# A change to a kernel

A Trainium2 kernel in Tile for eight cores. Each change is traced through the code before it is run; then its result is given, and at the end why.

## The inputs

From the reference program:

~~~python
kernel_name = 'mk_pixart_resid_d1_seqx_r4_f05788'
~~~

The reference program's inputs, by name, type and shape, before any split over the cores:

~~~text
x: bfloat16 [2, 1024, 256]
cond_1024: bfloat16 [2, 256]
ctx_1024: bfloat16 [2, 154, 256]
L0_xcond_q_mu: bfloat16 [1, 1, 256]
L0_xcond_q_logsig: bfloat16 [1, 1, 256]
L0_xcond_lnkv_g: bfloat16 [256]
L0_xcond_lnkv_b: bfloat16 [256]
L0_xcond_lnq_g: bfloat16 [256]
L0_xcond_lnq_b: bfloat16 [256]
L0_xcond_lnm_g: bfloat16 [256]
L0_xcond_lnm_b: bfloat16 [256]
L0_xcond_lnp_g: bfloat16 [256]
L0_xcond_lnp_b: bfloat16 [256]
L0_xcond_wk: bfloat16 [256, 256]
L0_xcond_bk: bfloat16 [256]
L0_xcond_wv: bfloat16 [256, 256]
L0_xcond_bv: bfloat16 [256]
L0_xcond_wq: bfloat16 [256, 256]
L0_xcond_bq: bfloat16 [256]
L0_xcond_wu: bfloat16 [256, 256]
L0_xcond_bu: bfloat16 [256]
L0_xcond_w1: bfloat16 [256, 256]
L0_xcond_b1: bfloat16 [256]
L0_xcond_w2: bfloat16 [256, 256]
L0_xcond_b2: bfloat16 [256]
L0_ffn_gate_w: bfloat16 [32, 256]
L0_ffn_gate_bias: bfloat16 [32]
L0_ffn_w_gate: bfloat16 [32, 128, 256]
L0_ffn_w_up: bfloat16 [32, 128, 256]
L0_ffn_w_down: bfloat16 [32, 256, 128]
L0_ffn_sh_gate: bfloat16 [256, 256]
L0_ffn_sh_up: bfloat16 [256, 256]
L0_ffn_sh_down: bfloat16 [256, 256]
~~~

## The kernel

This version passes the check below.

~~~python
import numpy as np
import concourse.bass as bass
from concourse import mybir
from concourse.masks import make_identity
BF = mybir.dt.bfloat16
F32 = mybir.dt.float32
FR = mybir.dt.float32r
AF = mybir.ActivationFunctionType
OP = mybir.AluOpType
AX = mybir.AxisListType
ALL = [list(range(8))]
NP = 77
LNEXP, GELU = "natural_log_exp_and_others", "gelu_and_others"
def input_shard_spec():
    e = ("core_a", "core_b", "hbm")
    return {
        "x": ("core_a", ("core_b", "hbm"), None),
        "cond_1024": ("core_a", None),
        "ctx_1024": ("core_a", None, None),
        "L0_ffn_w_gate": (e, None, None),
        "L0_ffn_w_up": (e, None, None),
        "L0_ffn_w_down": (e, None, None),
    }
def kernel(tc, ins, outs):
    nc = tc.nc
    V, A, G, T, S = nc.vector, nc.scalar, nc.gpsimd, nc.tensor, nc.sync
    out = outs[0]
    X = lambda n: ins["L0_xcond_" + n].ap()
    W = lambda n: ins["L0_ffn_" + n].ap()
    with tc.sbuf_pool(name="per", bufs=1) as P, tc.sbuf_pool(name="wk", bufs=2) as K, \
            tc.psum_pool(name="ps", bufs=2) as Q:
        every = [P.tile([128, 8, 768], BF, name=f"every{e}") for e in range(4)]
        stx = [P.tile([128, 8, 4], F32, name=f"stx{t}") for t in range(3)]
        yall = [P.tile([128, 8, 256], BF, name=f"yall{j}") for j in range(2)]
        with tc.collective(replica_groups=ALL, sems=9,
                           shared_outs=[t[:] for t in every + stx + yall]) as cc:
            ET = mybir.EngineType
            with tc.manual_schedule(engines={ET.Activation}):
                with tc.manual_schedule(engines={ET.PE, ET.DVE}):
                    r = body(tc, nc, V, A, G, T, S, ins, out, X, W, P, K, Q, every, stx, yall, cc)
                ffn(tc, nc, V, A, G, T, S, out, P, K, every, yall, cc, *r)
def body(tc, nc, V, A, G, T, S, ins, out, X, W, P, K, Q, every, stx, yall, cc):
    pid = V.partition_id()
    off = nc.s_assert_le((pid >> 2) << 2, 4)
    def bank(tag, shape, dt=F32):
        return Q.tile(shape, dt, tag=tag, name=tag)
    raw = {}
    def vec(eng, t, i, n):
        eng.dma_start(out=t[i:i + 1, :], in_=X(n).unsqueeze(0))
    def mat(eng, name, src):
        t = P.tile([128, 2, 256], BF, name="raw_" + name)
        eng.dma_start(out=t[:], in_=src.rearrange("(c p) j -> p c j", p=128))
        raw[name] = t
    def bcast(eng, name, src):
        t = P.tile([128, src.shape[-1]], BF, name="bc_" + name)
        eng.dma_start(out=t[:], in_=src.partition_broadcast(128))
        return t
    ctx = P.tile([NP, 2, 256], BF, name="ctx")
    S.dma_start(out=ctx[:], in_=ins["ctx_1024"].ap()[0].rearrange("(p j) d -> p j d", j=2))
    x = P.tile([128, 2, 256], BF, name="x")
    A.dma_start(out=x[:], in_=ins["x"].ap()[0].rearrange("(p j) d -> p j d", j=2))
    VN = [["lnkv_g", "lnkv_b"], ["bk", "bv"], ["lnm_g", "lnm_b", "b1"]]
    vecs = [P.tile([len(v), 256], BF, name=f"vecs{i}") for i, v in enumerate(VN)]
    for i, n in enumerate(VN[0]):
        vec(S, vecs[0], i, n)
    ls_b = bcast(S, "ls", X("q_logsig")[0, 0])
    mat(S, "wk", X("wk"))
    mat(S, "wq", X("wq"))
    mu_b = bcast(S, "mu", X("q_mu")[0, 0])
    for i, n in enumerate(VN[1]):
        vec(S, vecs[1], i, n)
    lq_b = bcast(S, "lq", X("lnq_g"))
    mat(S, "wv", X("wv"))
    mat(S, "wu", X("wu"))
    idf = P.tile([128, 128], F32, name="idf")
    make_identity(nc, idf[:])
    for i, n in enumerate(VN[2]):
        vec(G, vecs[2], i, n)
    rows = P.tile([1, 3, 256], BF, name="rows")
    G.dma_start(out=rows[:, 0], in_=X("bu").unsqueeze(0))
    G.dma_start(out=rows[:, 1], in_=X("b2").unsqueeze(0))
    G.dma_start(out=rows[:, 2], in_=ins["cond_1024"].ap())
    mat(S, "w1", X("w1"))
    mat(S, "w2", X("w2"))
    wnat = P.tile([128, 4, 768], BF, name="wnat")
    S.dma_start(out=wnat[:, :, 0:256], in_=W("w_gate").rearrange("e i h -> i e h"))
    S.dma_start(out=wnat[:, :, 256:512], in_=W("w_up").rearrange("e i h -> i e h"))
    for c in range(2):
        S.dma_start(
            out=wnat[:, :, 512 + c * 128:640 + c * 128],
            in_=W("w_down")[:, c * 128:(c + 1) * 128, :].rearrange("e h i -> h e i"))
    gp_b = bcast(S, "gp", X("lnp_g"))
    bp_b = bcast(S, "bp", X("lnp_b"))
    gwn = P.tile([32, 256], BF, name="gwn")
    S.dma_start(out=gwn[:], in_=W("gate_w"))
    gb_b = bcast(S, "gb", W("gate_bias"))
    mat(S, "shg", W("sh_gate"))
    mat(S, "shu", W("sh_up"))
    mat(S, "shd", W("sh_down"))
    A.preload_act_table_set(LNEXP)
    one77 = P.tile([128, 128], F32, name="one77")
    V.memset(one77[:], 1.0)
    onesr = P.tile([1, 128], FR, name="onesr")
    V.tensor_copy(out=onesr[:], in_=one77[:1])
    eps77 = P.tile([NP, 128], FR, name="eps77")
    V.tensor_scalar(out=eps77[:], in0=one77[:NP], scalar1=1e-8, scalar2=None, op0=OP.mult)
    mean_r = P.tile([128, 128], FR, name="mean_r")
    V.tensor_scalar(out=mean_r[:], in0=one77[:], scalar1=1.0 / 256, scalar2=None, op0=OP.mult)
    mhalf = P.tile([128, 1], F32, name="mhalf")
    V.memset(mhalf[:], -0.5)
    epst = P.tile([128, 1], F32, name="epst")
    V.memset(epst[:], 1e-5)
    stl = [P.tile([128, 4], F32, name=f"st{t}") for t in range(3)]
    for t in stl:
        V.memset(t[:], 0.0)
    VU = P.tile([NP, 2, 258], FR, name="VU")
    for m in range(2):
        V.tensor_copy(out=VU[:, m, 256:258], in_=one77[:NP, 0:2])
    idb = P.tile([128, 128], BF, name="idb")
    V.tensor_copy(out=idb[:], in_=idf[:])
    tie = P.tile([128, 32], F32, name="tie")
    G.iota(tie[:], pattern=[[1, 32]], base=0, channel_multiplier=0, allow_small_or_imprecise_dtypes=True)
    G.tensor_scalar(out=tie[:], in0=tie[:], scalar1=-1e-30, scalar2=None, op0=OP.mult)
    def rsq(src, np_, name, scale=1.0):
        n = src.shape[1]
        l = K.tile([128, n], F32, name=name + "l")
        r = K.tile([128, n], F32, name=name + "r")
        A.activation(out=l[:np_], in_=src, func=AF.Ln, bias=epst[:np_], scale=scale)
        A.activation(out=r[:np_], in_=l[:np_], func=AF.Exp, scale=-0.5)
        return r
    def bn(s, np_, name):
        st = K.tile([128, 6], F32, name=name + "st")
        V.bn_stats(out=st[:np_], in_=s)
        return st
    def agg(st, np_, name):
        mv = K.tile([128, 2], F32, name=name + "mv")
        V.bn_aggr(out=mv[:np_], in_=st[:np_])
        return mv
    def mstat(s, name):
        return agg(bn(s, 128, name), 128, name)
    J = range(2)
    cst = [bn(ctx[:, j], NP, f"lc{j}") for j in J]
    cmv = [agg(cst[j], NP, f"lc{j}") for j in J]
    cr_ = [rsq(cmv[j][:NP, 1:2], NP, f"lc{j}") for j in J]
    E_b = P.tile([128, 256], F32, name="E_b")
    A.activation(out=E_b[:], in_=ls_b[:], func=AF.Exp)
    xst = [bn(x[:, j], 128, f"lx{j}") for j in J]
    zc = [P.tile([NP, 256], F32, name=f"zc{j}") for j in J]
    for j in J:
        V.tensor_scalar(out=zc[j][:], in0=ctx[:, j], scalar1=cmv[j][:NP, 0:1], scalar2=cr_[j][:NP],
                        op0=OP.subtract, op1=OP.mult)
    xmv = [agg(xst[j], 128, f"lx{j}") for j in J]
    xr = [rsq(xmv[j][:, 1:2], 128, f"lx{j}") for j in J]
    wr = {}
    def conv(name):
        t = P.tile([128, 2, 256], FR, name="r_" + name)
        A.copy(out=t[:], in_=raw[name][:])
        wr[name] = t
    vcol = [P.tile([128, 2, len(v)], F32, name=f"vcol{i}") for i, v in enumerate(VN)]
    def columns(i):
        n = len(VN[i])
        vps = bank("O", [128, 2, 4], BF)
        for c in range(2):
            T.transpose(vps[:, c, 0:n], vecs[i][:, c * 128:(c + 1) * 128], idb[:n, :n])
        V.tensor_copy(out=vcol[i][:], in_=vps[:, :, 0:n])
    def col(n, c):
        i = [i for i in range(3) if n in VN[i]][0]
        k = VN[i].index(n)
        return vcol[i][:, c, k:k + 1]
    columns(0)
    N2 = 2 * NP
    xps = [bank("B", [128, 2, NP]) for c in range(2)]
    for c in range(2):
        for j in J:
            T.transpose(xps[c][:, j], zc[j][:, c * 128:(c + 1) * 128], idf[:NP, :NP])
    a0 = []
    for j in J:
        a = K.tile([128, 256], F32, name=f"a{j}")
        V.scalar_tensor_tensor(out=a[:], in0=x[:, j], scalar=xmv[j][:, 0:1], in1=E_b[:], op0=OP.subtract, op1=OP.mult)
        a0.append(a)
    conv("wk")
    xinT = P.tile([128, 2, N2], FR, name="xinT")
    V.tensor_scalar(out=xinT[:, 0], in0=xps[0][:].rearrange("p j n -> p (j n)"),
                    scalar1=col("lnkv_g", 0), scalar2=col("lnkv_b", 0), op0=OP.mult, op1=OP.add)
    A.activation(out=xinT[:, 1], in_=xps[1][:].rearrange("p j n -> p (j n)"), func=AF.Identity,
                 scale=col("lnkv_g", 1), bias=col("lnkv_b", 1))
    s = [None, None]
    for j in J:
        s[j] = K.tile([128, 256], F32, name=f"s{j}")
        V.scalar_tensor_tensor(out=s[j][:], in0=a0[j][:], scalar=xr[j][:], in1=mu_b[:], op0=OP.mult, op1=OP.add)
    wqp = bank("C", [128, 2, 256], BF)
    for c in range(2):
        for d in range(2):
            T.transpose(wqp[:, c, d * 128:(d + 1) * 128], raw["wq"][:, d, c * 128:(c + 1) * 128], idb[:])
    columns(1)
    kps = [bank("O", [128, N2]) for o in range(2)]
    for o in range(2):
        for c in range(2):
            T.matmul(kps[o][:], lhsT=wr["wk"][:, c, o * 128:(o + 1) * 128], rhs=xinT[:, c],
                     start=(c == 0), stop=(c == 1))
    wqg = P.tile([128, 2, 256], F32, name="wqg")
    wqs = P.tile([128, 2], F32, name="wqs")
    wqT = P.tile([128, 2, 256], FR, name="wqT")
    for c in range(2):
        V.tensor_tensor_reduce(out=wqg[:, c], in0=wqp[:, c], in1=lq_b[:], scale=16.0, scalar=0.0,
                               op0=OP.mult, op1=OP.add, accum_out=wqs[:, c:c + 1])
    V.tensor_scalar(out=wqs[:], in0=wqs[:], scalar1=-1.0 / 256, scalar2=None, op0=OP.mult)
    for c in range(2):
        A.activation(out=wqT[:, c], in_=wqg[:, c], func=AF.Identity, bias=wqs[:, c:c + 1], scale=1.0)
    kT = P.tile([128, 2, N2], FR, name="kT")
    A.activation(out=kT[:, 0], in_=kps[0][:], func=AF.Identity, bias=col("bk", 0), scale=1.0)
    V.tensor_scalar(out=kT[:, 1], in0=kps[1][:], scalar1=col("bk", 1), scalar2=None, op0=OP.add)
    class Stage:
        pass
    def stage_a(logits):
        g = Stage()
        g.Rb = K.tile([128, 256], F32, name="Rb")
        g.sT = [K.tile([128, 2, 128], FR, name=f"sT{j}") for j in J]
        g.mvs = [mstat(s[j][:], f"lq{j}") for j in J]
        sp = [flip(bank, T, s[j], idf) for j in J]
        rr = []
        for j in J:
            A.copy(out=g.sT[j][:], in_=sp[j][:])
            rr.append(rsq(g.mvs[j][:, 1:2], 128, f"lq{j}"))
        rp = []
        logits(g, [(0, 0), (0, 1)])
        rp.append(spread(bank, T, rr[0], idf))
        logits(g, [(1, 0)])
        rp.append(spread(bank, T, rr[1], idf))
        logits(g, [(1, 1)])
        for j in J:
            A.copy(out=g.Rb[:, j * 128:(j + 1) * 128], in_=rp[j][:])
        return g
    ga = stage_a(lambda g, l: None)
    conv("wv")
    Am = P.tile([128, 2, N2], FR, name="Am")
    aps = [bank("C", [128, N2]) for o in range(2)]
    for o in range(2):
        for c in range(2):
            T.matmul(aps[o][:], lhsT=wqT[:, c, o * 128:(o + 1) * 128], rhs=kT[:, c], start=(c == 0), stop=(c == 1))
    V.tensor_copy(out=Am[:, 0], in_=aps[0][:])
    A.copy(out=Am[:, 1], in_=aps[1][:])
    def center(dst, src, np_, name, eng):
        mv = agg(bn(src, np_, name), np_, name)
        eng.tensor_scalar(out=dst, in0=src, scalar1=mv[:np_, 0:1], scalar2=None, op0=OP.subtract)
    w1g = P.tile([128, 2, 256], FR, name="w1g")
    b1p = P.tile([128, 2], F32, name="b1p")
    wuc = P.tile([128, 2, 256], FR, name="wuc")
    w2c = P.tile([128, 2, 256], FR, name="w2c")
    crow = P.tile([1, 2, 256], FR, name="crow")
    def prep_values():
        for c in range(2):
            center(wuc[:, c], raw["wu"][:, c], 128, f"wu{c}", V)
        cr = P.tile([1, 2, 256], F32, name="cr")
        V.tensor_tensor(out=cr[:, 1], in0=rows[:, 1], in1=rows[:, 2], op=OP.add)
        center(crow[:, 0], rows[:, 0], 1, "cr0", V)
        center(crow[:, 1], cr[:, 1], 1, "cr1", V)
        vT = P.tile([128, 2, N2], FR, name="vT")
        vps = [bank("C", [128, N2]) for o in range(2)]
        for o in range(2):
            for c in range(2):
                T.matmul(vps[o][:], lhsT=wr["wv"][:, c, o * 128:(o + 1) * 128], rhs=xinT[:, c],
                         start=(c == 0), stop=(c == 1))
        for o in range(2):
            A.activation(out=vT[:, o], in_=vps[o][:], func=AF.Identity, bias=col("bv", o), scale=1.0)
        for m in range(2):
            ps = bank("O", [NP, 256])
            T.matmul(ps[:], lhsT=onesr[:, :NP], rhs=crow[:, 0], start=True, stop=False)
            for c in range(2):
                T.matmul(ps[:], lhsT=vT[:, c, m * NP:(m + 1) * NP], rhs=wuc[:, c], start=False, stop=(c == 1))
            A.copy(out=VU[:, m, 0:256], in_=ps[:])
    def prep_mlp():
        for c in range(2):
            center(w2c[:, c], raw["w2"][:, c], 128, f"w2{c}", V)
        columns(2)
        w1u = P.tile([128, 2, 256], FR, name="w1u")
        for c in range(2):
            A.activation(out=w1u[:, c], in_=raw["w1"][:, c], func=AF.Copy, scale=col("lnm_g", c))
        mp = bank("O", [128, 256])
        for c in range(2):
            T.matmul(mp[:], lhsT=mean_r[:], rhs=w1u[:, c], start=(c == 0), stop=(c == 1))
        for c in range(2):
            V.tensor_tensor(out=w1g[:, c], in0=w1u[:, c], in1=mp[:], op=OP.subtract)
        lmb = P.tile([128, 2], BF, name="lmb")
        V.tensor_copy(out=lmb[:], in_=vcol[2][:, :, 1])
        bps = bank("O", [128, 2])
        for o in range(2):
            for c in range(2):
                T.matmul(bps[:, o:o + 1], lhsT=raw["w1"][:, c, o * 128:(o + 1) * 128], rhs=lmb[:, c:c + 1],
                         start=(c == 0), stop=(c == 1))
        V.tensor_tensor(out=b1p[:], in0=bps[:], in1=vcol[2][:, :, 2], op=OP.add)
    sh = P.tile([128, 3, 2, 256], BF, name="sh")
    gwT = P.tile([128, 2, 32], BF, name="gwT")
    Bx = [P.tile([128, 256], F32, name=f"Bx{j}") for j in range(2)]
    def expert_in(e):
        tp = bank("O", [128, 768], BF)
        for b in range(6):
            T.transpose(tp[:, b * 128:(b + 1) * 128], wnat[:, e, b * 128:(b + 1) * 128], idb[:])
        return tp
    def expert_out(e, tp):
        mine = P.tile([128, 768], BF, name=f"mine{e}")
        A.copy(out=mine[:], in_=tp[:])
        cc.remote_dma_broadcast_einops(every[e][:], mine[:], remote_sem=cc.sems[e], repeat="R p f -> S p R f")
        cc.wait_inc(cc.sems[e], 16, acquire=[every[e][:]])
    def shared_in(i):
        tp = bank("O", [128, 2, 256], BF)
        for c in range(2):
            for o in range(2):
                T.transpose(tp[:, c, o * 128:(o + 1) * 128], raw[["shg", "shu", "shd"][i]][:, o, c * 128:(c + 1) * 128],
                            idb[:])
        return tp
    def shared_out(i, tp):
        A.copy(out=sh[:, i], in_=tp[:])
    def gate_in():
        gps = bank("O", [128, 2, 32], BF)
        for c in range(2):
            T.transpose(gps[:, c], gwn[:, c * 128:(c + 1) * 128], idb[:32, :32])
        return gps
    def warm(n):
        ps = bank("A", [128, 512])
        for _ in range(n):
            T.matmul(ps[:], lhsT=idb[:], rhs=raw["wk"][:].rearrange("p c j -> p (c j)"), start=True, stop=True)
    def attention():
        for t in range(3):
            nms = []
            lg = [bank("B", [NP, 256]) for m in range(2)]
            def logits(g, l):
                for j, m in l:
                    for c in range(2):
                        T.matmul(lg[m][:, j * 128:(j + 1) * 128], lhsT=Am[:, c, m * NP:(m + 1) * NP],
                                 rhs=g.sT[j][:, c], start=(c == 0), stop=(c == 1))
            if t == 0:
                g, _ = ga, logits(ga, [(0, 0), (1, 0), (0, 1), (1, 1)])
            else:
                g = stage_a(logits)
            Rb, mvs = g.Rb, g.mvs
            if t == 0:
                prep_values()
            elif t == 1:
                for j in J:
                    G.tensor_tensor(out=Bx[j][:], in0=x[:, j], in1=bp_b[:], op=OP.add)
            st = stl[t]
            e = K.tile([NP, 2, 256], FR, name="e")
            ls = K.tile([NP, 2, 256], F32, name="ls")
            nm = K.tile([NP, 2], F32, name="nm")
            for m in range(2):
                V.tensor_tensor_reduce(out=ls[:, m], in0=lg[m][:], in1=Rb[:NP], scale=1.0, scalar=-3.0e38,
                                       op0=OP.mult, op1=OP.max, accum_out=nm[:, m:m + 1])
                V.tensor_scalar(out=st[:NP, m:m + 1], in0=nm[:, m:m + 1], scalar1=-1.0, scalar2=None, op0=OP.mult)
                A.activation(out=e[:, m], in_=ls[:, m], func=AF.Exp, bias=st[:NP, m:m + 1], scale=1.0,
                             accum_out=st[:NP, 2 + m:3 + m])
            cc.remote_dma_broadcast_einops(stx[t][:], st[:], remote_sem=cc.sems[4 + t], repeat="R p f -> S p R f")
            cc.wait_inc(cc.sems[4 + t], 16, acquire=[stx[t][:]])
            up = [bank("C", [128, 258]) for j in J]
            for j in J:
                for m in range(2):
                    T.matmul(up[j][:], lhsT=eps77[:], rhs=VU[:, m], start=(m == 0), stop=False)
            if t == 0:
                prep_mlp()
            ti = [expert_in(2 * t), expert_in(2 * t + 1)] if t < 2 else [shared_in(0), shared_in(1)]
            if t:
                warm(6)
            for j in J:
                n_ = K.tile([128, 1], F32, name=f"nms{j}")
                V.tensor_scalar(out=n_[:], in0=mvs[j][:, 0:1], scalar1=-1.0, scalar2=None, op0=OP.mult)
                nms.append((n_, mvs[j]))
            if t == 2:
                shared_out(0, ti[0])
            else:
                expert_out(2 * t, ti[0])
            grp = stx[t][:NP, bass.ds(off, 4), :]
            d = K.tile([NP, 2, 4], F32, name="d")
            for c in range(2):
                V.tensor_scalar(out=d[:, c], in0=grp[:, :, c], scalar1=st[:NP, c:c + 1], scalar2=-80.0,
                                op0=OP.subtract, op1=OP.max)
            w = K.tile([NP, 2, 4], F32, name="w")
            A.activation(out=w[:], in_=d[:], func=AF.Exp, scale=-1.0)
            if t == 2:
                shared_out(1, ti[1])
                t2 = shared_in(2)
                shared_out(2, t2)
                t3 = gate_in()
                A.copy(out=gwT[:], in_=t3[:])
            else:
                expert_out(2 * t + 1, ti[1])
            ws = K.tile([NP, 2, 4], F32, name="ws")
            Ss = K.tile([NP, 2], F32, name="Ss")
            for c in range(2):
                V.scalar_tensor_tensor(out=ws[:, c], in0=w[:, c], scalar=1.0, in1=grp[:, :, 2 + c],
                                       op0=OP.mult, op1=OP.mult, accum_out=Ss[:, c:c + 1])
            V.reciprocal(out=Ss[:], in_=Ss[:])
            fVU = K.tile([NP, 2, 258], FR, name="fVU")
            for m in range(2):
                V.tensor_scalar(out=fVU[:, m], in0=VU[:, m], scalar1=Ss[:, m:m + 1], scalar2=None, op0=OP.mult)
            A.preload_act_table_set(GELU)
            for j in J:
                for m in range(2):
                    T.matmul(up[j][:], lhsT=e[:, m, j * 128:(j + 1) * 128], rhs=fVU[:, m], start=False, stop=(m == 1))
            sn, np_, gT = [], [], []
            for j in J:
                rd = K.tile([128, 1], F32, name=f"rd{j}")
                V.reciprocal(out=rd[:], in_=up[j][:, 256:257])
                q = K.tile([128, 256], F32, name=f"sn{j}")
                V.scalar_tensor_tensor(out=q[:], in0=up[j][:, 0:256], scalar=rd[:], in1=s[j][:], op0=OP.mult,
                                       op1=OP.add)
                sn.append(q)
                np_.append(flip(bank, T, q, idf))
            rms = []
            warm(2)
            for j in J:
                jk = K.tile([128, 256], F32, name=f"jk{j}")
                m2 = K.tile([128, 1], F32, name=f"m2{j}")
                A.activation(out=jk[:], in_=sn[j][:], func=AF.Square, bias=nms[j][0][:], scale=1.0, accum_out=m2[:])
                v2 = K.tile([128, 1], F32, name=f"v2{j}")
                G.tensor_scalar(out=v2[:], in0=m2[:], scalar1=1.0 / 256, scalar2=1e-5, op0=OP.mult, op1=OP.add)
                rm = K.tile([128, 1], F32, name=f"rm{j}")
                G.tensor_tensor(out=rm[:], in0=v2[:], in1=mhalf[:], op=OP.pow)
                rms.append(rm)
            op = []
            nT = K.tile([128, 2, 256], FR, name="nT")
            for j in J:
                V.tensor_copy(out=nT[:, :, j * 128:(j + 1) * 128], in_=np_[j][:])
            hp = [bank("B", [128, 256]) for o in range(2)]
            rp = bank("O", [128, 2, 128])
            Rm = K.tile([128, 256], F32, name="Rm")
            for o in range(2):
                for c in range(2):
                    T.matmul(hp[o][:], lhsT=w1g[:, c, o * 128:(o + 1) * 128], rhs=nT[:, c],
                             start=(c == 0), stop=(c == 1))
                if o == 0:
                    for j in J:
                        T.transpose(rp[:, j], rms[j][:, 0:1].to_broadcast([128, 128]), idf[:])
            warm(2)
            A.copy(out=Rm[:], in_=rp[:].rearrange("p j k -> p (j k)"))
            for o in range(2):
                hh = K.tile([128, 256], F32, name="hh")
                V.tensor_tensor(out=hh[:], in0=hp[o][:], in1=Rm[:], op=OP.mult)
                gT.append(K.tile([128, 256], FR, name=f"gT{o}"))
                A.activation(out=gT[o][:], in_=hh[:], func=AF.Gelu, bias=b1p[:, o:o + 1], scale=1.0)
            for j in J:
                op.append(bank("C", [128, 256]))
                T.matmul(op[j][:], lhsT=onesr[:], rhs=crow[:, 1], start=True, stop=False)
            A.preload_act_table_set(LNEXP)
            s3, mv3, r3, a = [], [], [], []
            for c in range(2):
                for j in J:
                    T.matmul(op[j][:], lhsT=gT[c][:, j * 128:(j + 1) * 128], rhs=w2c[:, c], start=False, stop=(c == 1))
            warm(7)
            for j in J:
                s3.append(K.tile([128, 256], F32, name=f"s3{j}"))
                V.scalar_tensor_tensor(out=s3[j][:], in0=sn[j][:], scalar=nms[j][1][:, 0:1], in1=op[j][:],
                                       op0=OP.subtract, op1=OP.add)
                a.append(K.tile([128, 256], F32, name=f"a{j}"))
                G.tensor_tensor(out=a[j][:], in0=s3[j][:], in1=gp_b[:], op=OP.mult)
            mv3.append(mstat(s3[0][:], "lp0"))
            m3 = K.tile([128, 1], F32, name="m3")
            jk = K.tile([128, 256], F32, name="jk1")
            A.activation(out=jk[:], in_=s3[1][:], func=AF.Square, accum_out=m3[:])
            r3.append(rsq(mv3[0][:, 1:2], 128, "lp0"))
            r3.append(rsq(m3[:], 128, "lp1", scale=1.0 / 256))
            for j in J:
                s[j] = K.tile([128, 256], F32, name=f"s{j}")
                V.scalar_tensor_tensor(out=s[j][:], in0=a[j][:], scalar=r3[j][:], in1=(bp_b if t < 2 else Bx[j])[:],
                                       op0=OP.mult, op1=OP.add)
    attention()
    return s, idf, idb, gb_b, tie, sh, gwT, rsq, agg, bn, bank
def ffn(tc, nc, V, A, G, T, S, out, P, K, every, yall, cc, s, idf, idb, gb_b, tie, sh, gwT, rsq, agg, bn, bank):
    J = range(2)
    x2 = s
    hTs, combs, hs = [], [], []
    for j in J:
        mv = agg(bn(x2[j][:], 128, f"lh{j}"), 128, f"lh{j}")
        r = rsq(mv[:, 1:2], 128, f"lh{j}")
        h = K.tile([128, 256], F32, name=f"z{j}")
        V.tensor_scalar(out=h[:], in0=x2[j][:], scalar1=mv[:, 0:1], scalar2=r[:], op0=OP.subtract, op1=OP.mult)
        hs.append(h)
    for j, h in enumerate(hs):
        tp = bank("A", [128, 2, 128])
        for c in range(2):
            T.transpose(tp[:, c], h[:, c * 128:(c + 1) * 128], idf[:])
        hi = P.tile([128, 2, 128], BF, name=f"hi{j}")
        lo = P.tile([128, 2, 128], BF, name=f"lo{j}")
        A.copy(out=hi[:], in_=tp[:])
        V.tensor_tensor(out=lo[:], in0=tp[:], in1=hi[:], op=OP.subtract)
        hTs.append((hi, lo))
    A.preload_act_table(AF.Silu)
    for j in J:
        rl = bank("B", [128, 32])
        for i, a in enumerate(hTs[j]):
            for c in range(2):
                T.matmul(rl[:], lhsT=a[:, c], rhs=gwT[:, c], start=(i + c == 0), stop=(i + c == 2))
        combs.append(route(K, P, V, A, rl, gb_b, tie, j))
    for j in J:
        hT, cb = hTs[j][0], combs[j]
        o = bank("O", [128, 256])
        gps = bank("A", [128, 2, 128])
        ups = bank("B", [128, 2, 128])
        for w_, ps in ((0, gps), (1, ups)):
            for q in range(2):
                for c in range(2):
                    T.matmul(ps[:, q], lhsT=sh[:, w_, c, q * 128:(q + 1) * 128], rhs=hT[:, c],
                             start=(c == 0), stop=(c == 1))
        sg = K.tile([128, 2, 128], BF, name="ssg")
        A.activation(out=sg[:], in_=gps[:], func=AF.Silu)
        ac = K.tile([128, 2, 128], BF, name="sac")
        V.tensor_tensor(out=ac[:], in0=ups[:], in1=sg[:], op=OP.mult)
        for q in range(2):
            T.matmul(o[:], lhsT=ac[:, q], rhs=sh[:, 2, q], start=(q == 0), stop=False)
        for b in range(8):
            ex = [(el, r) for el in range(4) for r in range(8)][b * 4:b * 4 + 4]
            cps = bank("C", [128, 4, 128])
            gps = bank("A", [128, 4, 128])
            ups = bank("B", [128, 4, 128])
            for k, (el, r) in enumerate(ex):
                ee = r * 4 + el
                T.matmul(cps[:, k], lhsT=cb[:, ee:ee + 1].to_broadcast([128, 128]), rhs=idb[:],
                         start=True, stop=True)
            for ps, base in ((ups, 256), (gps, 0)):
                for k, (el, r) in enumerate(ex):
                    for c in range(2):
                        T.matmul(ps[:, k], lhsT=every[el][:, r, base + c * 128:base + (c + 1) * 128],
                                 rhs=hT[:, c], start=(c == 0), stop=(c == 1))
            sg = K.tile([128, 4, 128], BF, name="sg")
            cs = K.tile([128, 4, 128], BF, name="cs")
            uc = K.tile([128, 4, 128], BF, name="uc")
            ac = K.tile([128, 4, 128], BF, name="ac")
            A.copy(out=cs[:], in_=cps[:])
            V.tensor_tensor(out=uc[:], in0=ups[:], in1=cs[:], op=OP.mult)
            A.activation(out=sg[:], in_=gps[:], func=AF.Silu)
            V.tensor_tensor(out=ac[:], in0=uc[:], in1=sg[:], op=OP.mult)
            for k, (el, r) in enumerate(ex):
                T.matmul(o[:], lhsT=ac[:, k], rhs=every[el][:, r, 512:768], start=False, stop=(b == 7 and k == 3))
        y = P.tile([128, 256], BF, name=f"y{j}")
        V.tensor_tensor(out=y[:], in0=o[:], in1=x2[j][:], op=OP.add)
        cc.remote_dma_broadcast_einops(yall[j][:], y[:], remote_sem=cc.sems[7 + j], repeat="R p f -> S p R f")
        cc.wait_inc(cc.sems[7 + j], 16, acquire=[yall[j][:]])
        S.dma_start(
            out=out[:, :, :].flatten_outer_dims().rearrange("(r p j) d -> p r j d", p=128, j=2)[:, :, j, :],
            in_=yall[j][:])
def flip(bank, T, z, idf):
    tp = bank("A", [128, 2, 128])
    for c in range(2):
        T.transpose(tp[:, c], z[:, c * 128:(c + 1) * 128], idf[:])
    return tp
def spread(bank, T, r, idf):
    rp = bank("O", [128, 128])
    T.transpose(rp[:], r[:, 0:1].to_broadcast([128, 128]), idf[:])
    return rp
def route(K, P, V, A, rl, gb_b, tie, j):
    th = K.tile([128, 32], F32, name="th")
    A.activation(out=th[:], in_=rl[:], func=AF.Tanh, scale=0.5)
    sc = K.tile([128, 32], F32, name="sc")
    V.tensor_scalar(out=sc[:], in0=th[:], scalar1=0.5, scalar2=0.5, op0=OP.mult, op1=OP.add)
    sb = K.tile([128, 8, 2, 2], F32, name="sb")
    V.tensor_tensor(out=sb[:].rearrange("p a b c -> p (a b c)"), in0=sc[:], in1=gb_b[:], op=OP.add)
    m = K.tile([128, 8, 2], F32, name="gm")
    sm = K.tile([128, 8, 2], F32, name="gsm")
    V.tensor_tensor(out=m[:], in0=sb[:, :, :, 0], in1=sb[:, :, :, 1], op=OP.max)
    V.tensor_tensor(out=sm[:], in0=sb[:, :, :, 0], in1=sb[:, :, :, 1], op=OP.add)
    g1 = K.tile([128, 8], F32, name="g1")
    g2 = K.tile([128, 8], F32, name="g2")
    V.tensor_tensor(out=g1[:], in0=m[:, :, 0], in1=m[:, :, 1], op=OP.add)
    V.tensor_tensor(out=g2[:], in0=sm[:, :, 0], in1=sm[:, :, 1], op=OP.max)
    V.tensor_tensor(out=g1[:], in0=g1[:], in1=g2[:], op=OP.max)
    t8 = K.tile([128, 8], F32, name="t8")
    V.max(out=t8[:], in_=g1[:])
    mk = K.tile([128, 8, 4], F32, name="mk")
    V.scalar_tensor_tensor(out=mk[:], in0=g1[:].unsqueeze(2).to_broadcast([128, 8, 4]), scalar=t8[:, 3:4],
                           in1=sb[:].rearrange("p a b c -> p a (b c)"), op0=OP.is_ge, op1=OP.mult)
    mf = mk[:].rearrange("p a b -> p (a b)")
    V.tensor_tensor(out=mf, in0=mf, in1=tie[:], op=OP.add)
    e8 = K.tile([128, 8], F32, name="e8")
    V.max(out=e8[:], in_=mf)
    w = K.tile([128, 32], F32, name="rw")
    sw = K.tile([128, 1], F32, name="sw")
    V.scalar_tensor_tensor(out=w[:], in0=mf, scalar=e8[:, 7:8], in1=sc[:], op0=OP.is_ge, op1=OP.mult,
                           accum_out=sw[:])
    V.tensor_scalar(out=sw[:], in0=sw[:], scalar1=1e-20, scalar2=None, op0=OP.add)
    V.reciprocal(out=sw[:], in_=sw[:])
    cb = P.tile([128, 32], BF, name=f"cb{j}")
    V.tensor_scalar(out=cb[:], in0=w[:], scalar1=sw[:], scalar2=2.5, op0=OP.mult, op1=OP.mult)
    return cb
~~~

## The check

Each version is built for the chip and then run in the instruction-level simulator with its race detector on. The run must end, and the outputs must be finite and agree with the reference within bounds. A version can fail by a data race, a semaphore race, a deadlock, NaN or inf, wrong values, a read of memory that it has not written, or a refusal by the build. The simulator fills memory that was never written with NaN and refuses most reads of bytes that still belong to an earlier tile. Tile gives a tile its slot at its first write; tiles of one tag take their slots in the order in which the code first writes them, while other ready work may be reordered; a deadlock over slots is found when the kernel is built.

## Change 1, to the kernel above

~~~diff
--- before.py
+++ after.py
@@ -76,10 +76,10 @@
     make_identity(nc, idf[:])
     for i, n in enumerate(VN[2]):
         vec(G, vecs[2], i, n)
-    rows = P.tile([1, 3, 256], BF, name="rows")
-    G.dma_start(out=rows[:, 0], in_=X("bu").unsqueeze(0))
-    G.dma_start(out=rows[:, 1], in_=X("b2").unsqueeze(0))
-    G.dma_start(out=rows[:, 2], in_=ins["cond_1024"].ap())
+    rows = P.tile([3, 256], BF, name="rows")
+    G.dma_start(out=rows[0:1], in_=X("bu").unsqueeze(0))
+    G.dma_start(out=rows[1:2], in_=X("b2").unsqueeze(0))
+    G.dma_start(out=rows[2:3], in_=ins["cond_1024"].ap())
     mat(S, "w1", X("w1"))
     mat(S, "w2", X("w2"))
     wnat = P.tile([128, 4, 768], BF, name="wnat")
@@ -100,8 +100,6 @@
     A.preload_act_table_set(LNEXP)
     one77 = P.tile([128, 128], F32, name="one77")
     V.memset(one77[:], 1.0)
-    onesr = P.tile([1, 128], FR, name="onesr")
-    V.tensor_copy(out=onesr[:], in_=one77[:1])
     eps77 = P.tile([NP, 128], FR, name="eps77")
     V.tensor_scalar(out=eps77[:], in0=one77[:NP], scalar1=1e-8, scalar2=None, op0=OP.mult)
     mean_r = P.tile([128, 128], FR, name="mean_r")
@@ -118,6 +116,9 @@
         V.tensor_copy(out=VU[:, m, 256:258], in_=one77[:NP, 0:2])
     idb = P.tile([128, 128], BF, name="idb")
     V.tensor_copy(out=idb[:], in_=idf[:])
+    sel = P.tile([3, 2], FR, name="sel")
+    V.tensor_copy(out=sel[:, 0:1], in_=idf[:3, 0:1])
+    V.tensor_tensor(out=sel[:, 1:2], in0=idf[:3, 1:2], in1=idf[:3, 2:3], op=OP.add)
     tie = P.tile([128, 32], F32, name="tie")
     G.iota(tie[:], pattern=[[1, 32]], base=0, channel_multiplier=0, allow_small_or_imprecise_dtypes=True)
     G.tensor_scalar(out=tie[:], in0=tie[:], scalar1=-1e-30, scalar2=None, op0=OP.mult)
@@ -157,9 +158,9 @@
         A.copy(out=t[:], in_=raw[name][:])
         wr[name] = t
     vcol = [P.tile([128, 2, len(v)], F32, name=f"vcol{i}") for i, v in enumerate(VN)]
-    def columns(i):
+    def columns(i, tag="O"):
         n = len(VN[i])
-        vps = bank("O", [128, 2, 4], BF)
+        vps = bank(tag, [128, 2, 4], BF)
         for c in range(2):
             T.transpose(vps[:, c, 0:n], vecs[i][:, c * 128:(c + 1) * 128], idb[:n, :n])
         V.tensor_copy(out=vcol[i][:], in_=vps[:, :, 0:n])
@@ -174,25 +175,26 @@
         for j in J:
             T.transpose(xps[c][:, j], zc[j][:, c * 128:(c + 1) * 128], idf[:NP, :NP])
     a0 = []
-    for j in J:
+    def scaled(j):
         a = K.tile([128, 256], F32, name=f"a{j}")
         V.scalar_tensor_tensor(out=a[:], in0=x[:, j], scalar=xmv[j][:, 0:1], in1=E_b[:], op0=OP.subtract, op1=OP.mult)
         a0.append(a)
-    conv("wk")
+    s = [None, None]
+    def slot(j):
+        s[j] = K.tile([128, 256], F32, name=f"s{j}")
+        V.scalar_tensor_tensor(out=s[j][:], in0=a0[j][:], scalar=xr[j][:], in1=mu_b[:], op0=OP.mult, op1=OP.add)
+    scaled(0)
     xinT = P.tile([128, 2, N2], FR, name="xinT")
     V.tensor_scalar(out=xinT[:, 0], in0=xps[0][:].rearrange("p j n -> p (j n)"),
                     scalar1=col("lnkv_g", 0), scalar2=col("lnkv_b", 0), op0=OP.mult, op1=OP.add)
     A.activation(out=xinT[:, 1], in_=xps[1][:].rearrange("p j n -> p (j n)"), func=AF.Identity,
                  scale=col("lnkv_g", 1), bias=col("lnkv_b", 1))
-    s = [None, None]
-    for j in J:
-        s[j] = K.tile([128, 256], F32, name=f"s{j}")
-        V.scalar_tensor_tensor(out=s[j][:], in0=a0[j][:], scalar=xr[j][:], in1=mu_b[:], op0=OP.mult, op1=OP.add)
+    conv("wk")
+    scaled(1)
     wqp = bank("C", [128, 2, 256], BF)
     for c in range(2):
         for d in range(2):
             T.transpose(wqp[:, c, d * 128:(d + 1) * 128], raw["wq"][:, d, c * 128:(c + 1) * 128], idb[:])
-    columns(1)
     kps = [bank("O", [128, N2]) for o in range(2)]
     for o in range(2):
         for c in range(2):
@@ -205,11 +207,15 @@
         V.tensor_tensor_reduce(out=wqg[:, c], in0=wqp[:, c], in1=lq_b[:], scale=16.0, scalar=0.0,
                                op0=OP.mult, op1=OP.add, accum_out=wqs[:, c:c + 1])
     V.tensor_scalar(out=wqs[:], in0=wqs[:], scalar1=-1.0 / 256, scalar2=None, op0=OP.mult)
-    for c in range(2):
-        A.activation(out=wqT[:, c], in_=wqg[:, c], func=AF.Identity, bias=wqs[:, c:c + 1], scale=1.0)
+    slot(0)
+    conv("wv")
+    columns(1, "A")
     kT = P.tile([128, 2, N2], FR, name="kT")
     A.activation(out=kT[:, 0], in_=kps[0][:], func=AF.Identity, bias=col("bk", 0), scale=1.0)
     V.tensor_scalar(out=kT[:, 1], in0=kps[1][:], scalar1=col("bk", 1), scalar2=None, op0=OP.add)
+    slot(1)
+    for c in range(2):
+        A.activation(out=wqT[:, c], in_=wqg[:, c], func=AF.Identity, bias=wqs[:, c:c + 1], scale=1.0)
     class Stage:
         pass
     def stage_a(logits):
@@ -221,6 +227,8 @@
         rr = []
         for j in J:
             A.copy(out=g.sT[j][:], in_=sp[j][:])
+            if j == 1:
+                logits(g, None)
             rr.append(rsq(g.mvs[j][:, 1:2], 128, f"lq{j}"))
         rp = []
         logits(g, [(0, 0), (0, 1)])
@@ -231,15 +239,20 @@
         for j in J:
             A.copy(out=g.Rb[:, j * 128:(j + 1) * 128], in_=rp[j][:])
         return g
-    ga = stage_a(lambda g, l: None)
-    conv("wv")
     Am = P.tile([128, 2, N2], FR, name="Am")
-    aps = [bank("C", [128, N2]) for o in range(2)]
-    for o in range(2):
-        for c in range(2):
-            T.matmul(aps[o][:], lhsT=wqT[:, c, o * 128:(o + 1) * 128], rhs=kT[:, c], start=(c == 0), stop=(c == 1))
-    V.tensor_copy(out=Am[:, 0], in_=aps[0][:])
-    A.copy(out=Am[:, 1], in_=aps[1][:])
+    def amat(g, l):
+        if l is not None:
+            return
+        aps = [bank("C", [128, N2]) for o in range(2)]
+        for o in range(2):
+            for c in range(2):
+                T.matmul(aps[o][:], lhsT=wqT[:, c, o * 128:(o + 1) * 128], rhs=kT[:, c], start=(c == 0), stop=(c == 1))
+        V.tensor_copy(out=Am[:, 0], in_=aps[0][:])
+        A.copy(out=Am[:, 1], in_=aps[1][:])
+    ga = stage_a(amat)
+    columns(2)
+    vT = P.tile([128, 2, N2], FR, name="vT")
+    vps = [bank("C", [128, N2]) for o in range(2)]
     def center(dst, src, np_, name, eng):
         mv = agg(bn(src, np_, name), np_, name)
         eng.tensor_scalar(out=dst, in0=src, scalar1=mv[:np_, 0:1], scalar2=None, op0=OP.subtract)
@@ -247,40 +260,36 @@
     b1p = P.tile([128, 2], F32, name="b1p")
     wuc = P.tile([128, 2, 256], FR, name="wuc")
     w2c = P.tile([128, 2, 256], FR, name="w2c")
-    crow = P.tile([1, 2, 256], FR, name="crow")
+    crow = P.tile([3, 256], FR, name="crow")
+    for c in range(2):
+        center(wuc[:, c], raw["wu"][:, c], 128, f"wu{c}", V)
+    center(crow[:], rows[:], 3, "cr", V)
+    w1u = P.tile([128, 2, 256], FR, name="w1u")
     def prep_values():
-        for c in range(2):
-            center(wuc[:, c], raw["wu"][:, c], 128, f"wu{c}", V)
-        cr = P.tile([1, 2, 256], F32, name="cr")
-        V.tensor_tensor(out=cr[:, 1], in0=rows[:, 1], in1=rows[:, 2], op=OP.add)
-        center(crow[:, 0], rows[:, 0], 1, "cr0", V)
-        center(crow[:, 1], cr[:, 1], 1, "cr1", V)
-        vT = P.tile([128, 2, N2], FR, name="vT")
-        vps = [bank("C", [128, N2]) for o in range(2)]
         for o in range(2):
             for c in range(2):
                 T.matmul(vps[o][:], lhsT=wr["wv"][:, c, o * 128:(o + 1) * 128], rhs=xinT[:, c],
                          start=(c == 0), stop=(c == 1))
         for o in range(2):
             A.activation(out=vT[:, o], in_=vps[o][:], func=AF.Identity, bias=col("bv", o), scale=1.0)
+    def prep_up():
+        pss = []
         for m in range(2):
             ps = bank("O", [NP, 256])
-            T.matmul(ps[:], lhsT=onesr[:, :NP], rhs=crow[:, 0], start=True, stop=False)
+            T.matmul(ps[:], lhsT=sel[:, 0:1].to_broadcast([3, NP]), rhs=crow[:], start=True, stop=False)
             for c in range(2):
                 T.matmul(ps[:], lhsT=vT[:, c, m * NP:(m + 1) * NP], rhs=wuc[:, c], start=False, stop=(c == 1))
-            A.copy(out=VU[:, m, 0:256], in_=ps[:])
+            pss.append(ps)
+        for m in range(2):
+            A.copy(out=VU[:, m, 0:256], in_=pss[m][:])
     def prep_mlp():
-        for c in range(2):
-            center(w2c[:, c], raw["w2"][:, c], 128, f"w2{c}", V)
-        columns(2)
-        w1u = P.tile([128, 2, 256], FR, name="w1u")
         for c in range(2):
             A.activation(out=w1u[:, c], in_=raw["w1"][:, c], func=AF.Copy, scale=col("lnm_g", c))
         mp = bank("O", [128, 256])
         for c in range(2):
             T.matmul(mp[:], lhsT=mean_r[:], rhs=w1u[:, c], start=(c == 0), stop=(c == 1))
         for c in range(2):
-            V.tensor_tensor(out=w1g[:, c], in0=w1u[:, c], in1=mp[:], op=OP.subtract)
+            center(w2c[:, c], raw["w2"][:, c], 128, f"w2{c}", G)
         lmb = P.tile([128, 2], BF, name="lmb")
         V.tensor_copy(out=lmb[:], in_=vcol[2][:, :, 1])
         bps = bank("O", [128, 2])
@@ -288,6 +297,10 @@
             for c in range(2):
                 T.matmul(bps[:, o:o + 1], lhsT=raw["w1"][:, c, o * 128:(o + 1) * 128], rhs=lmb[:, c:c + 1],
                          start=(c == 0), stop=(c == 1))
+        return mp, bps
+    def prep_mlp2(mp, bps):
+        for c in range(2):
+            V.tensor_tensor(out=w1g[:, c], in0=w1u[:, c], in1=mp[:], op=OP.subtract)
         V.tensor_tensor(out=b1p[:], in0=bps[:], in1=vcol[2][:, :, 2], op=OP.add)
     sh = P.tile([128, 3, 2, 256], BF, name="sh")
     gwT = P.tile([128, 2, 32], BF, name="gwT")
@@ -325,7 +338,7 @@
             nms = []
             lg = [bank("B", [NP, 256]) for m in range(2)]
             def logits(g, l):
-                for j, m in l:
+                for j, m in l or []:
                     for c in range(2):
                         T.matmul(lg[m][:, j * 128:(j + 1) * 128], lhsT=Am[:, c, m * NP:(m + 1) * NP],
                                  rhs=g.sT[j][:, c], start=(c == 0), stop=(c == 1))
@@ -349,6 +362,9 @@
                 V.tensor_scalar(out=st[:NP, m:m + 1], in0=nm[:, m:m + 1], scalar1=-1.0, scalar2=None, op0=OP.mult)
                 A.activation(out=e[:, m], in_=ls[:, m], func=AF.Exp, bias=st[:NP, m:m + 1], scale=1.0,
                              accum_out=st[:NP, 2 + m:3 + m])
+            if t == 0:
+                prep_up()
+                pm = prep_mlp()
             cc.remote_dma_broadcast_einops(stx[t][:], st[:], remote_sem=cc.sems[4 + t], repeat="R p f -> S p R f")
             cc.wait_inc(cc.sems[4 + t], 16, acquire=[stx[t][:]])
             up = [bank("C", [128, 258]) for j in J]
@@ -356,7 +372,7 @@
                 for m in range(2):
                     T.matmul(up[j][:], lhsT=eps77[:], rhs=VU[:, m], start=(m == 0), stop=False)
             if t == 0:
-                prep_mlp()
+                prep_mlp2(*pm)
             ti = [expert_in(2 * t), expert_in(2 * t + 1)] if t < 2 else [shared_in(0), shared_in(1)]
             if t:
                 warm(6)
@@ -439,7 +455,7 @@
                 A.activation(out=gT[o][:], in_=hh[:], func=AF.Gelu, bias=b1p[:, o:o + 1], scale=1.0)
             for j in J:
                 op.append(bank("C", [128, 256]))
-                T.matmul(op[j][:], lhsT=onesr[:], rhs=crow[:, 1], start=True, stop=False)
+                T.matmul(op[j][:], lhsT=sel[:, 1:2].to_broadcast([3, 128]), rhs=crow[:], start=True, stop=False)
             A.preload_act_table_set(LNEXP)
             s3, mv3, r3, a = [], [], [], []
             for c in range(2):
~~~

### Trace

1. The diff, hunk by hunk.
- `rows` turns from [1,3,256] to [3,256]: bu, b2 and cond on partitions 0, 1, 2.
- `onesr` goes. `sel` [3,2] FR arrives, built on VectorE from `idf`.
- `columns` gains a tag argument; the second call uses "A" instead of "O".
- `scaled(j)` and `slot(j)` replace two loops; `conv("wk")`, `conv("wv")` and the `wqT` activations move.
- `stage_a` calls `logits(g, None)` at j = 1; `amat` computes `Am` there (tag C).
- `columns(2)`, `vT`, `vps`, `w1u` and the `wuc`/`crow` centring leave the prep functions.
- `prep_values` is split; `prep_up` holds two "O" banks. `prep_mlp` returns `mp, bps`, and `prep_mlp2` reads them. `w2c` is centred on G.
- `prep_up` and `prep_mlp` run before the `stx` broadcast at t = 0.
- Two matmuls take `sel[...].to_broadcast` and `crow[:]`.

2. `rows`. Three DMAs write `rows[0:1]`, `rows[1:2]` and `rows[2:3]`, each one row of 256 bf16. `center(crow[:], rows[:], 3, "cr", V)` reads partitions 0 to 2 only. Does it touch unwritten partitions? `bn` writes `st[:3]`, `agg` reads `st[:3]` and writes `mv[:3]`, and the subtraction uses `mv[:3, 0:1]`. All three rows are covered.

3. `sel`. Column 0 is `idf[:3, 0:1]` = (1,0,0). Column 1 is `idf[:3, 1:2]` + `idf[:3, 2:3]` = (0,1,0)+(0,0,1) = (0,1,1). `make_identity` writes `idf` above. Both VectorE inputs start at partition 0, so the different-quadrant hang in the Trainium skill's VectorE page does not apply. The matmul with column 0 gives every output row centred bu. Column 1 gives centred b2 plus centred cond. Centring is linear, so this equals the old centring of b2 + cond apart from rounding. The zero weights multiply finite rows, so no NaN arises.

4. Are the matmul operands legal? lhsT is [3,77] or [3,128] and rhs is [3,256], both FR and both on partitions 0 to 2, so the contraction agrees. The outputs are `ps` [77,256] and `op[j]` [128,256]: 1024 bytes, one bank. The lhsT has step 0 in the free dimension. Unchanged lines use a step-0 operand in bf16 (`cb[...]`) and F32 (the transposes), but not in FR. The Trainium skill does not say that an FR stationary operand may step 0, nor that it may not. A small doubt about the build remains.

5. PE, DVE and Activation follow program order, so a slot deadlock needs a third tile of a tag first written before the reader of an older one. Tag O comes first.
- `columns(0)` is read at once by V.
- `kps[0]`, `kps[1]` are two live; the `kT` lines read both before `stage_a`.
- `spread` writes two; the `Rb` copies end them.
- `columns(2)` writes one and reads it at once.
- `prep_up` writes `pss[0]`, `pss[1]`, both live, then two `A.copy` release them.
- `mp` takes the first freed slot and `bps` the second.

Does any O tile get written between `prep_mlp` and `prep_mlp2(*pm)`? Only the `up` matmuls stand there, tag C. `prep_mlp2` reads both `mp` and `bps`, and `expert_in` follows. Live count never exceeds two.

6. Tag A: the bank from `columns(1, "A")` is read by the V copy inside the call; then `sp[0]` and `sp[1]` are both live until their `A.copy`. `warm` first runs after that. At most two are live.

7. Tag C: `wqp` is read by the two `tensor_tensor_reduce` before `amat`. `aps[0]` and `aps[1]` are written in `stage_a` and copied there. `vps` is made by `Q.tile` before `attention`, but it gets its slots at its first write in `prep_values`, after the `aps` copies. The `vT` activations release both before `up` is written. `up` is read by `rd` and `q` before `op`. Tag B: `xps` is read by the `xinT` lines before `lg`.

8. `amat` inside `stage_a`. Are its sources ready? `kT` and `wqT` are both written above; `kT` needs `vcol[1]`, which `columns(1, "A")` wrote just before. The PE order is the flips, four `aps` matmuls, then `spread`. `A.copy` of `aps[1]` follows `A.copy` of `sT[1]`, whose flip precedes it on PE. No engine waits on something later in another queue. The later list calls return at `if l is not None`. At t = 1 and 2 the None call reaches `for j, m in l or []` and emits nothing. At t = 0 `logits(ga, ...)` reads `Am`, complete by then.

9. `scaled` and `slot`. `scaled(0)` appends first, `scaled(1)` second, so `a0[0]` and `a0[1]` match. `slot(0)` and `slot(1)` run after both and before `stage_a` reads `s[j]`. `xr` and `E_b` are written well above. `conv("wk")` precedes the `kps` matmuls; `conv("wv")` precedes `prep_values`.

10. t = 0 in order. `lg` matmuls; `prep_values` writes `vT`; the loop over m writes `e`, `st`; `prep_up` reads `vT`, `wuc`, `crow`, `sel` and writes `VU[:, m, 0:256]`; columns 256 and 257 were written at setup. Then `up` reads `VU`. Is `VU` read earlier anywhere? Its readers are `up` and `fVU`, both later. `st` is complete before its broadcast, and nothing in the prep functions writes it. The semaphore counts and indices are unchanged.

11. `prep_mlp`. `w1u` scales by `col("lnm_g", c)`, from `columns(2)` before `attention`. `mp` reads `w1u`. `w1g` is written in `prep_mlp2`, before `hp` reads it. In `bps`, each o finishes both c before the next o starts, so the second start's bit clearing destroys no open sum.

12. `center(w2c[:, c], ..., G)`. V makes `mv`; G reads bf16 SBUF and a [P,1] F32 scalar, and writes FR in SBUF. No operand is in PSUM, so the GpSimd prohibition is respected. Tile orders V to G and G to the PE read of `w2c`. GpSimd is only about two times slower here. A pointer scalar and an FR output on this engine are new; the Trainium skill does not state a bar.

13. Space: `cr` and `onesr` go and `rows` and `crow` shrink, while `sel` adds 8 bytes before padding. No growth threatens the limit. Is a removed name still used? Both `onesr` uses are replaced, and both `crow[:, k]` uses as well.

14. Weighing. No certain fault was found. Values agree by linearity, slots never exceed two per tag in program order, and every moved read follows its write. The riskiest new access is the `up` seed reading `VU` from `prep_up`, closed by `prep_up()` standing before the `up` matmuls. The remaining doubt is a build refusal over the step-0 FR `sel` operand or the GpSimd centring. The forecast is a pass.

Verdict before the run: it passes the check (chance of passing: 83 in 100).

### Result

The version passed the check.

## Why change 1 passed

A near version deadlocked:

~~~text
concourse.bass_interp.DeadlockException: Deadlock detected!
Tile O_301 (needed by I-302, InstMatmult from kernel.py::165) is waiting for a slot of tag 'O' (without tag= or offset=, a tile's tag is its name) of pool 'ps' (bufs=2); all of that tag's slots are held by O_285, O_286.
If the tiles on a line above must be live at the same time, raise bufs= for their tag or give some of them another tag.
Core 0, ins I-303, InstMatmult from kernel.py::165 deadlocked waiting for instruction I-302, InstMatmult from kernel.py::165 to start in instruction I-303
[cut]
~~~

From that version to this one:

~~~diff
--- before.py
+++ after.py
@@ -159,7 +159,7 @@
         wr[name] = t
     vcol = [P.tile([128, 2, len(v)], F32, name=f"vcol{i}") for i, v in enumerate(VN)]
-    def columns(i):
+    def columns(i, tag="O"):
         n = len(VN[i])
-        vps = bank("O", [128, 2, 4], BF)
+        vps = bank(tag, [128, 2, 4], BF)
         for c in range(2):
             T.transpose(vps[:, c, 0:n], vecs[i][:, c * 128:(c + 1) * 128], idb[:n, :n])
@@ -210,5 +210,5 @@
     slot(0)
     conv("wv")
-    columns(1)
+    columns(1, "A")
     kT = P.tile([128, 2, N2], FR, name="kT")
     A.activation(out=kT[:, 0], in_=kps[0][:], func=AF.Identity, bias=col("bk", 0), scale=1.0)
~~~

The place most exposed to failure is tag `"O"` around `kps`. `kps[0]` and `kps[1]` take both slots (`bufs=2`). Their readers are the two `kT` lines, which need `col("bk", 0)` and `col("bk", 1)`, so they need `vcol[1]`, which only `columns(1, ...)` writes.

Change 1 moves that call from before the `kps` matmuls to after them, ahead of `kT`. `columns(1, "A")` puts its bank in tag `"A"`, so its transposes wait for no `kps` slot. `V.tensor_copy` then fills `vcol[1]`, the `kT` lines run, and both O slots come free. Tag A has no earlier tile here: the first `flip` comes in `stage_a`.

The near version called `columns(1)` with `bank("O", ...)`. Its message says that O_301 waits while O_285 and O_286 hold the tag. I-302 and I-303 stand on line 165, which by the hunk headers is the `T.transpose` in `columns`. Only the tag of the `columns(1)` bank differs in the version that passed, so O_301 is that bank and the two held tiles are the `kps`. The transpose waits for a slot, the slot for `kT`, and `kT` for the transpose's result. The build finds this, so no program would exist.

In the original kernel `columns(1)` stood before `kps` and its bank was read at once; that order protected it. The deciding rule, that a third live tile of a tag must wait for a release, comes from the message and from `bufs=2`.

The trace in hindsight. The forecast was right, and its slot count is sound for tag O. Steps 5 and 6 decided it: together they show two live `kps` in O and the moved `columns` bank in A. Neither joins them: step 5 says "the `kT` lines read both before `stage_a`" without noting that those reads need `columns(1)`, and step 8, which does note it, does not return to the slots, so the role of the new tag is missed. Step 14 names the `VU` read as riskiest instead.

Step 12 is false in "GpSimd is only about two times slower here": the Trainium skill gives that ratio for two-input operations, and this `tensor_scalar` has one tensor input, for which it gives roughly line rate.

Step 6's "At most two are live" and step 14's "slots never exceed two per tag in program order" are false for tag A. In `attention`, the `warm(2)` after the two `np_` flips takes a third A tile before the `nT` copies read `np_`. It only waits: those copies run on VectorE and need nothing from `warm`, so a slot comes free.

The result settles for build and simulator the doubts on the step-0 FR `sel` operand and the GpSimd centring; on a chip both are not run.

To carry over. When a call that takes a PSUM tile is moved between the writes and the reads of other tiles of its tag, count the live tiles against `bufs` and check whether those reads need the call's own result.
